# A change to a kernel

A Trainium2 kernel in raw Bass. Each change is traced through the code before it is run; then its result is given, and at the end why.

## The inputs

From the reference program:

~~~python
kernel_name = 'mk_hybrid_d2_jaxref_r8_c460b9'
~~~

The reference program's inputs, by name, type and shape:

~~~text
L0_attn_a_x: float32 [1, 2048, 256]
L0_attn_a_Wq: float32 [256, 256]
L0_attn_a_Wk: float32 [256, 256]
L0_attn_a_Wv: float32 [256, 256]
L0_attn_a_Wo: float32 [256, 256]
L0_attn_b_Wq: float32 [256, 256]
L0_attn_b_Wk: float32 [256, 256]
L0_attn_b_Wv: float32 [256, 256]
L0_attn_b_Wo: float32 [256, 256]
L0_ffn_w_gate: float32 [1024, 256]
L0_ffn_w_up: float32 [1024, 256]
L0_ffn_w_down: float32 [256, 1024]
L1_attn_a_W_attn: float32 [256, 768]
L1_attn_a_W_proj: float32 [256, 256]
L1_attn_a_lambda_q1: float32 [256]
L1_attn_a_lambda_k1: float32 [256]
L1_attn_a_lambda_q2: float32 [256]
L1_attn_a_lambda_k2: float32 [256]
L1_attn_b_Wkv: float32 [256, 64]
L1_attn_b_Wkup: float32 [64, 256]
L1_attn_b_Wvup: float32 [64, 256]
L1_attn_b_Wq: float32 [256, 256]
L1_attn_b_Wqr: float32 [256, 64]
L1_attn_b_Wkr: float32 [64, 64]
L1_attn_b_Wo: float32 [256, 256]
L1_ffn_weight: float32 [256, 256]
L1_ffn_scale: float32 [256]
~~~

## The kernel

This version passes the check below. Parts that the changes do not touch are left out, as marked.

~~~python
from contextlib import ExitStack
import numpy as np
import concourse.bass as bass
from concourse import mybir
F32 = mybir.dt.float32
F32R = mybir.dt.float32r
BF16 = mybir.dt.bfloat16
I32 = mybir.dt.int32
ALU = mybir.AluOpType
ACT = mybir.ActivationFunctionType
AX = mybir.AxisListType
P = 128
T, D, HID = 2048, 256, 1024
H, DH = 16, 16
NB = T // P
CH = 512
NC = T // CH
BPC = CH // P
KD = D // P
# ... lines 20 to 26 left out
ROPE = 64
LATENT = 64
LN_EPS = 1e-5
EPS = 1e-7
LOWEST = -3.0e38
# ... lines 32 to 48 left out
    def next(self):
        self.k += 1
        return self.base + self.k
class Layer:
    def __init__(self, name, causal, zeros, rope, sem):
        self.name, self.causal, self.zeros, self.rope = name, causal, zeros, rope
# ... lines 55 to 77 left out
        self.pieces = []
# ... lines 79 to 87 left out
        self.slot_free = [s(f"slot_free{i}") for i in range(SLOTS)]
# ... lines 89 to 102 left out
        for step in self.steps:
# ... lines 104 to 111 left out
        steps, left = self.steps[:at + 1] + [("hand",)], list(pieces)
        for step in self.steps[at + 1:]:
# ... lines 114 to 120 left out
        self.steps = steps
        self.pieces = [x for x in pieces if x]
    def diagonal(self, u):
        _, c, sb, off = self.units[u]
        return self.causal and sb >= BPC * c
    def plan(self):
        width = lambda u: (CH - self.units[u][3]) / CH
        ones, done_at, turned = [], [], None
        values = [] if self.causal else [(0.0, ("val", n, i)) for n in range(NB // 2) for i in range(2)]
# ... lines 130 to 143 left out
        done_at.append(sum(x[0] for x in ones))
# ... lines 145 to 159 left out
        whole = run
# ... lines 161 to 171 left out
        steps, late, run, given, at = [], [], 0.0, 0.0, 0
        rests = list(REST_ORDER) if self.zeros else []
        for cost, step in twos:
# ... lines 175 to 194 left out
            if step[0] == "pv" and step[1] in self.chunk_last:
                assert not late
                cell = self.chunk_last.index(step[1])
                steps.append(("save", cell))
# ... lines 199 to 212 stand in the diff
    ctx = ExitStack()
    with ctx:
# ... lines 215 to 223 left out
        HT = sb("HT", [P, NC, KD, CH])
        ON = HT[:].rearrange("p c k t -> p (c k t)").rearrange("p (b d) -> p b d", d=D)
        VO = sb("VO", [P, NB * H * VW + 2 * DH - VW])
        VALL = VO[:, 0:NB * H * VW].rearrange("p (b h d) -> p b h d", h=H, d=VW)
        VALUES = VALL[:, :, :, 0:DH]
# ... lines 229 to 231 left out
        QF = sb_at("QF", [P, 2 * NP * T], F32, q_at)
        k_at = next_offset()
        KR = sb("KR", [P, 2 * NP * T], F32R)
        KF = sb_at("KF", [P, 2 * NP * T], F32, k_at)
        PF = sb("PF", [P, SETS * HG * CH])
        PT = PF[:].rearrange("p (u j t) -> p u j t", u=SETS, j=HG)
        wa_at = next_offset()
        WA = sb("WA", [P, 6144])
# ... lines 240 to 243 left out
        WC = sb("WC", [P, 3072])
# ... lines 245 to 262 left out
        NW = sb("NW", [P, 8, BPC])
        LAM = sb("LAM", [P, 8])
        QSC = sb("QSC", [P, 1])
        SEL = sb("SEL", [P, 2])
        PS = ctx.enter_context(nc.psum_tensor("PS", [P, 8 * CH], F32))
        bank = lambda b, n=CH, o=0: PS[:, b * CH + o:b * CH + o + n]
# ... lines 269 to 273 left out
        Y2_LOW = QF[:, 3072:4096].rearrange("p (b d) -> p b d", d=D)
        TH = PF[:, 0:1024].rearrange("p (x t) -> p x t", x=2)
        TA = PF[:, 1024:2048].rearrange("p (x t) -> p x t", x=2)
        Y2 = PF[:, 2048:3072].rearrange("p (b d) -> p b d", d=D)
        CUM = PF[:, 2048:4096].rearrange("p (x k t) -> p x k t", x=2, k=KD)
        CKV = PF[0:LATENT, 3072:4096].rearrange("p (x t) -> p x t", x=2)
        VH = PF[:, 4096:5120].rearrange("p (k t) -> p k t", k=KD)
        VS = PF[:, 5120:6144].rearrange("p (x t) -> p x t", x=2)
        STG = [PF[:, o:o + 2 * CH].rearrange("p (i t) -> p i t", i=2) for o in (4096, 5120, 2048, 3072)]
# ... lines 283 to 288 left out
        COS = KF[0:ROPE, 4096:4096 + T]
        SIN = KF[0:ROPE, 4096 + T:4096 + 2 * T]
        RA = WA[0:ROPE, 5120:6144].rearrange("p (x t) -> p x t", x=2)
# ... lines 292 to 299 left out
        W2 = {"q": sq(WC, 0), "o": sq(WC, 512)}
        WN = sq(WC, 1024)
        SCALE = WC[:, 1536:1792]
        WKV = WC[:, 1792:1920].rearrange("p (k n) -> p k n", k=KD)
        WQR = [WC[:, 1920 + 128 * i:2048 + 128 * i].rearrange("p (k n) -> p k n", k=KD) for i in range(2)]
        WKR = [WC[0:LATENT, 2176 + 64 * i:2240 + 64 * i] for i in range(2)]
        WKUP = WC[0:LATENT, 2304:2560]
        WVUP = WC[0:LATENT, 2560:2816]
# ... lines 308 to 327 left out
        rope_tab_in = sem("rope_tab_in")
        const_ready = sem("const_ready")
        gp = sem("gp")
        d_ready, d_free = sem("d_ready"), sem("d_free")
        a_ready, a_free = sem("a_ready"), sem("a_free")
# ... lines 333 to 335 left out
        high_ready = sem("high_ready")
        rope_ready = sem("rope_ready")
        rope_split = sem("rope_split")
# ... lines 339 to 341 left out
        parts_out = [sem(f"parts_out{i}") for i in range(len(STG))]
        k_in = [sem(f"b_k_in{c}") for c in range(NC)]
        q_in = [sem(f"b_q_in{c}") for c in range(NC)]
        n2_ready, n2_tanh = sem("n2_ready"), sem("n2_tanh")
        lam_dots, lam_exp, lam_done = sem("lam_dots"), sem("lam_exp"), sem("lam_done")
# ... lines 347 to 349 left out
        vc = sem("vc")
# ... lines 351 to 359 left out
        HAS_NORM = {"in", "o0", "ffn", "lin", "o1", "hyp", "o2"}
        def with_norms(steps):
            found, pending = [], None
            for k, c in steps:
                found.append((k, c))
                if pending is not None:
                    found.append(("nt", pending))
# ... lines 367 to 381 stand in the diff
        N_TRANSPOSED = 16
# ... lines 383 to 410 stand in the diff
                    use(A_AT, a_used, 4 + len(A_AT) % 4)
# ... lines 412 to 424 stand in the diff
        STACK_DMAS = 16 * 12
        ROW_DMAS = 16 * 8
        ROPE_DMAS = 16 * 8
        PARTS_ORDER = {"p0": [("q", 0), ("q", 1), ("k", 0), ("k", 1)], "p1": [("k", 0), ("q", 0), ("k", 1), ("q", 1)]}
        PARTS_ORDER["p2"] = PARTS_ORDER["p0"]
        STACK_IN = {"a": NC, "b": 0, "c": NC}
        part_at, part_uses = [], [0] * len(STG)
# ... lines 432 to 437 left out
        passed = {n: sem(f"passed_{n}") for n in ("sp", "pool", "dve")}
# ... lines 439 to 441 left out
        def _(sp):
# ... lines 443 to 461 left out
            def stored(n):
                i, uses = part_at[n]
                sp.wait_ge(parts_out[i], 16 * (uses + 1))
            def project_b(c, d0):
                t = slice(c * CH, (c + 1) * CH)
                for i, (w, e) in enumerate(PARTS_ORDER["p1"]):
                    n = parts.next() - 1
                    parts_b[c, w, e] = n
                    sp.wait_ge(d_free, d0 + i + 1)
# ... lines 471 to 475 left out
                if c < NC - 1:
                    load_b("k", c)
            def load_b(w, c):
# ... lines 479 to 485 stand in the diff
                if L.rope:
                    tiles += [(scr_r[w][:, :, t], ROPE) for w in "qk"]
                for i, (dst, rows) in enumerate(tiles):
                    if i == 0 and c > 0:
# ... lines 490 to 496 stand in the diff
                    if (kind, c, i) == ("p0", 1, 0):
                        sp.wait_ge(a_free, wt_done)
                        sp.wait_ge(const_ready, N_CONST)
                    if c > 0:
                        load_chunk(L, c - 1, range(3 * i // len(tiles), 3 * (i + 1) // len(tiles)))
                        if L.rope and i < 4:
                            load_rope(L, c - 1, range(i, i + 1))
                parts_at[L.name, c] = parts.k
# ... lines 505 to 534 left out
            def attention_steps(L):
# ... lines 536 to 543 left out
                for at, step in enumerate(L.steps):
# ... lines 545 to 547 left out
                    if L.rope and step[0] == "max" and L.jobs[step[1]][1] == NP - 1:
                        n = step[1] // NP + AR_RING
                        if len(L.tiles) <= n < n_tiles:
                            for slot, uses in L.taken[at]:
                                sp.wait_ge(L.slot_free[slot], uses)
# ... lines 553 to 556 left out
                    if step[0] == "rope":
                        n = step[1]
# ... lines 559 to 565 stand in the diff
                        if i == 0:
                            if g > 1:
                                sp.wait_ge(L.pv_done, (g - 1) * L.n_group)
                            elif L.zeros:
                                for n in REST_ORDER:
                                    slot, uses = L.slot_at["rest", n][0]
                                    sp.wait_ge(L.slot_free[slot], uses)
# ... lines 573 to 606 left out
            for kind, steps in PROGRAM:
                if steps is None:
                    attention(att[kind])
                    if kind == "A":
# ... lines 611 to 616 left out
                        for i in range(2):
                            for h in range(2):
                                o = half * (h if i == 0 else 1 - h)
                                dst = slice(o, o + half)
                                src = slice(half * h, half * (h + 1))
# ... lines 622 to 640 stand in the diff
        def _(pool):
            g_ = nc.gpsimd
            order = Count()
            def link(ins):
                ins.then_inc(gp, 1)
                pool.wait_ge(gp, order.next())
# ... lines 647 to 676 left out
            def attention_steps(L):
                for step in L.steps:
# ... lines 679 to 692 left out
                    if step[0] == "score" and L.diagonal(step[1]):
                        _, u, q = step
# ... lines 695 to 700 left out
            for kind, steps in PROGRAM:
                if steps is None:
                    L = att[kind]
                    if L.zeros:
                        suffixes()
                        pool.sem_inc(L.rest_used, 2)
# ... lines 707 to 713 stand in the diff
                        for n, w in enumerate(("q", "k")):
                            for i in range(2):
                                dst = W1A[w].rearrange("p k (h i d) -> p k h i d", i=2, d=DH // 2)[:, :, :, i, :]
                                o = (2 * i + n) * half
                                src = WAT[:, :, o:o + half].rearrange("p k (h d) -> p k h d", d=DH // 2)
                                for kk in range(KD):
                                    g_.tensor_copy(dst[:, kk], src[:, kk]).then_inc(perm_done, 1)
        @block.tensor
        def _(pe):
            mm = nc.tensor.matmul
            nd, na = Count(), Count()
            def d_bank():
# ... lines 726 to 731 stand in the diff
                if before:
                    pe.wait_ge(a_free, before)
                return b
            def over_k(dst, left, right, n=KD):
                for k in range(n):
                    ins = mm(dst, left(k), right(k), start=k == 0, stop=k == n - 1)
                return ins
# ... lines 739 to 742 left out
            def weight_transposes():
# ... lines 744 to 751 left out
                for m in range(0, HID // P, 2):
# ... lines 753 to 755 left out
                    ins.then_inc(a_ready, 1)
                for w in ("q", "k", "v", "o"):
                    b = a_bank()
                    for i in range(4):
# ... lines 760 to 766 stand in the diff
                    if j == 0:
                        norm_of[c] = norms.next() - 1
                        pe.wait_ge(norm_ready, norms.k)
                    b = a_bank()
                    for i in range(BPC):
# ... lines 772 to 783 stand in the diff
                    half_rows(j - KD, lambda kk, i: x[:, kk, blk(i)], lambda kk: OUTW[k][:, kk, :], KD, d_bank, d_ready)
                if k in ("hyp", "hypout") and j < KD:
# ... lines 786 to 791 stand in the diff
            def half_rows(h, left, right, n_k, ring, ready):
                b = ring()
                for i in range(2):
                    ins = over_k(bank(b, D, i * D), lambda k: left(k, 2 * h + i), right, n_k)
                ins.then_inc(ready, 1)
            def main(k, c, d0, a0):
                if k == "wt":
# ... lines 799 to 808 stand in the diff
                pe.wait_ge(a_free, HT_AT[norm_of[c]])
                if k in ("p0", "p1"):
                    L, W, _ = PROJ[k]
# ... lines 812 to 815 left out
                    for w, e in PARTS_ORDER[k]:
                        b = d_bank()
# ... lines 818 to 842 stand in the diff
                            b = d_bank()
                            over_k(bank(b), lambda kk: W[:, kk, m * P:(m + 1) * P], ht).then_inc(d_ready, 1)
                    for h in range(BPC // 2):
                        b = d_bank()
                        for i in range(2):
                            for m in range(HID // P):
                                if h == 0 and i == 0:
                                    pe.wait_ge(d_free, d0 + 2 * m + 2)
# ... lines 851 to 878 left out
            def attention(L):
# ... lines 880 to 882 left out
                for at, step in enumerate(L.steps):
# ... lines 884 to 964 left out
                    if step[0] == "pv":
                        u = step[1]
                        g, c, sb_, off = L.units[u]
                        first, last = u in L.chunk_first, u in L.chunk_last
                        if first and u > 0:
                            pe.wait_ge(L.out_saved, g * NC + c)
# ... lines 971 to 974 left out
                        for j in range(HG):
                            ins = mm(PS[32 * j:32 * j + 2 * DH, 7 * CH + off:8 * CH], v_tile(sb_, HG * g + j), PT[:, u % SETS, j, off:CH],
# ... lines 977 to 991 stand in the diff
            sc = nc.scalar
            na, nd = Count(), Count()
            c_tanh, c_v, c_n2 = Count(), Count(), Count()
            def take(dst, src_of, scale=1.0, rows=P):
                n = na.next() - 1
                act.wait_ge(a_ready, n + 1)
                src = src_of(A_AT[n][0])
# ... lines 999 to 1004 stand in the diff
                        for m in range(2):
                            take(w[:, k, m * CH:(m + 1) * CH], bank).then_inc(a_free, 1)
                for m in range(4):
                    take(WDT[:, 2 * m:2 * m + 2, :], lambda b: bank(b).rearrange("p (m d) -> p m d", d=D)).then_inc(a_free, 1)
                for w in ("q", "k", "v", "o"):
                    take(WL[w], lambda b: bank(b).rearrange("p (k e) -> p k e", k=KD)).then_inc(a_free, 1)
            def main(k, c, d0, a0):
                if k == "wt":
                    weight_copies()
                if k == "lin":
                    for e in range(KD):
                        n = c_v.next()
# ... lines 1017 to 1054 stand in the diff
                        act.wait_ge(d_ready, d0 + 2 * m + 1)
                        if n > 2:
# ... lines 1057 to 1067 stand in the diff
                    take(HT[:, c, j, :], bank).then_inc(a_free, 1)
            parts, rope_parts = Count(), Count()
            gates = []
            for kind, steps in PROGRAM:
                if steps is None:
                    L = att[kind]
                    act.sem_inc(L.out_read, 1)
                    for step in L.steps:
# ... lines 1076 to 1093 left out
                        if step[0] == "rest":
                            slot, uses = L.slot_at[step][0]
# ... lines 1096 to 1099 left out
                        if step[0] == "val" and step[2] == 1:
                            b0 = 2 * step[1]
                            take(VALUES[:, b0:b0 + 2].rearrange("p b h d -> p (b h) d"),
                                 lambda b: bank(b).rearrange("p (x d) -> p x d", d=DH)).then_inc(a_free, 1)
                        if step[0] == "piece":
                            piece(*step[1:], low=True)
                        if step[0] == "save":
                            cell = step[1]
                            act.wait_ge(L.pv_done, L.chunk_last[cell] + 1)
# ... lines 1109 to 1116 stand in the diff
            order = Count()
            nd = Count()
            c_tanh, c_parts, c_n2, c_ropes = Count(), Count(), Count(), Count()
# ... lines 1120 to 1124 left out
            def bank_in():
                n = nd.next() - 1
                dve.wait_ge(d_ready, n + 1)
                return D_AT[n][0]
# ... lines 1129 to 1136 left out
            def norm(c):
                n = norms.next() - 1
                link(*[v.bn_stats(ST[:, i, :], X[:, BPC * c + i, :]) for i in range(BPC)])
                link(*[v.bn_aggr(MV[:, i, :], ST[:, i, :]) for i in range(BPC)])
                link(v.tensor_scalar(NW[:, 0, :], MV[:, :, 1], LN_EPS, None, ALU.add))
                rsqrt(NW[:, 1, :], NW[:, 0, :], NW[:, 2, :])
                if n >= 2:
                    dve.wait_ge(a_free, HT_AT[n - 2])
                for i in range(BPC):
                    ins = v.tensor_scalar(lnh(n)[:, i, :], X[:, BPC * c + i, :], MV[:, i, 0:1], NW[:, 1, i:i + 1],
                                          ALU.subtract, ALU.mult)
                ins.then_inc(norm_ready, 1)
            def residual(c, halves=range(2)):
                for h in halves:
# ... lines 1151 to 1153 left out
                    ins.then_inc(d_free, 1)
                    order_x(ins)
            def order_x(ins):
                dve.wait_ge(d_free, nd.k)
            def low_part(rows, n, src, factor):
                dve.wait_ge(high_ready, n + 1)
                stg = STG[part_at[n][0]]
# ... lines 1161 to 1192 stand in the diff
                        bg = bank_in()
                        dve.wait_ge(tanh_ready, n)
                        v.scalar_tensor_tensor(out=TA[:, n % 2, :], in0=TH[:, n % 2, :], scalar=1.0, in1=bank(bg),
                                               op0=ALU.add, op1=ALU.mult).then_inc(d_free, 1)
                        dve.wait_ge(d_free, nd.k)
                        bu = bank_in()
                        v.scalar_tensor_tensor(out=GT[:, m, :], in0=TA[:, n % 2, :], scalar=0.5, in1=bank(bu),
                                               op0=ALU.mult, op1=ALU.mult).then_inc(d_free, 1)
                    residual(c)
                if k == "lin":
                    for e in range(KD):
# ... lines 1204 to 1214 left out
                        ins = v.scalar_tensor_tensor(out=VH[:, e, :], in0=bank(b), scalar=float(D) ** 0.5 / T, in1=CUM[:, c % 2, e, :],
                                                     op0=ALU.mult, op1=ALU.mult)
                        ins.then_inc(d_free, 1)
# ... lines 1218 to 1239 stand in the diff
                    link(v.tensor_tensor(NW[:, 3, :], NW[:, 0, :], NW[:, 1, :], ALU.mult))
                    v.tensor_scalar(NW[:, 4, :], NW[:, 3, :], EPS, None, ALU.max).then_inc(n2_ready, 1)
# ... lines 1242 to 1248 stand in the diff
                    link(v.tensor_scalar(NW[:, 7, :], NW[:, 7, :], EPS, None, ALU.max))
                    link(v.reciprocal(NW[:, 7, :], NW[:, 7, :]))
                    link(v.tensor_scalar(NW[:, 7, :], NW[:, 7, :], MAX_NORM, 1.0, ALU.mult, ALU.min))
                    link(v.tensor_tensor(NW[:, 7, :], NW[:, 7, :], NW[:, 6, :], ALU.mult))
                    done = []
                    for i in range(BPC):
                        x = X[:, BPC * c + i, :]
                        done.append(v.scalar_tensor_tensor(out=x, in0=y2[:, i, :], scalar=NW[:, 7, i:i + 1], in1=x,
                                                           op0=ALU.mult, op1=ALU.add))
                    if k == "hypout":
                        done[-1].then_inc(x_done, 1)
# ... lines 1260 to 1266 stand in the diff
                found = {}
                def clink(ins):
                    ins.then_inc(L.chain, 1)
                    dve.wait_ge(L.chain, chain.next())
                for at, step in enumerate(L.steps):
                    if step[0] in ("mtr", "otr", "rope"):
                        slot, uses = L.slot_at[step][0]
                        dve.wait_ge(L.slot_ready[slot], uses)
# ... lines 1275 to 1363 left out
            def attention(L):
# ... lines 1365 to 1368 left out
                if L.rope:
                    dve.wait_ge(a_free, A_COUNT[L_KEY[L.name]])
                attention_steps(L)
            for kind, steps in PROGRAM:
                if steps is None:
                    if kind == "A":
                        dve.wait_ge(const_ready, N_CONST)
# ... lines 1376 to 1388 stand in the diff
          "L0b_q": "L0_attn_b_Wq", "L0b_k": "L0_attn_b_Wk", "L0b_v": "L0_attn_b_Wv", "L0b_o": "L0_attn_b_Wo",
          "gate": "L0_ffn_w_gate", "up": "L0_ffn_w_up", "down": "L0_ffn_w_down", "attn": "L1_attn_a_W_attn",
# ... lines 1391 to 1411 left out
~~~

## The check

Each version is built for the chip and then run in the instruction-level simulator with its race detector on. The run must end, and the outputs must be finite and agree with the reference within bounds. A version can fail by a data race, a semaphore race, a deadlock, NaN or inf, wrong values, a read of memory that it has not written, or a refusal by the build. The simulator fills memory that was never written with NaN and refuses most reads of bytes that still belong to an earlier tile. The race detector takes semaphore waits and drains, with what follows from them, as order. Queue order serves between TensorE's matmuls and transposes, except in the row-tile case below; on another engine it does not order a compute instruction's write after an earlier compute instruction's read, whatever the distance. It also counts as data races, when nothing orders them, two engines on one PSUM bank and 32-partition quadrant, reads included; two matmuls from different row tiles of one tiling mode into one bank and quadrant; and two Pool instructions in which different Q7 cores both read or both write the same 16 partitions, the cores being counted from each operand's start partition. A wait on an engine's compute instruction covers its earlier compute instructions. Most reads of SBUF or PSUM bytes last written under another tensor's name are refused, padding included.

## Change 1, to the kernel above

~~~diff
--- before.py
+++ after.py
@@ -199,14 +199,36 @@
                 late.append((run + 3.0, ("otr", cell)))
         steps += [x for _, x in ones[at:]]
         self.steps = steps + [x for _, x in late]
-N_PARTS = {"o0": 4, "o1": 4, "o2": 4, "hyp": 3, "hypout": 3, "nt": 2}
+_T, _M, _R, _V = (0, 1), (1, 0), (2, 0), (0, 2)
+PARTS = {"nt": [_T, _T], "p2": [(1, 1), _M, _M, _M, _R, _R, _V]}
+PARTS.update({k: [_T, _T, _M, _M, (0, 0)] for k in ("o0", "o1", "o2")})
+PARTS.update({"hyp": [_M, _M, (0, 0), (0, 0), (0, 0)], "hypout": [_M, _M, (0, 0), (0, 0)]})
 def tail_pieces(o, last, more):
-    whole = lambda k, c, n: [(k, c, j) for j in range(n)]
-    out = lambda c: [(o, c, 0), (o, c, 1), (o, c, 2), None, (o, c, 3), None]
-    hyp = lambda c: [(last, c, 0), None, (last, c, 1), None]
-    return out(0) + out(1) + whole("nt", 0, 2) + hyp(0) + out(2) + [(last, 0, 2)] + whole("nt", 1, 2) + more
-TAIL = {"b": tail_pieces("o1", "hyp", []),
-        "c": tail_pieces("o2", "hypout", [("hypout", 1, 0), None, ("hypout", 1, 1), ("nt", 2, 0), ("nt", 2, 1), ("hypout", 1, 2)])}
+    out = lambda c: [(o, c, 0), (o, c, 1), (o, c, 2), None, (o, c, 3), (o, c, 4)]
+    turn = lambda c: [("nt", c, 0), ("nt", c, 1)]
+    hyp = lambda c: [(last, c, 0), None, (last, c, 1), (last, c, 2)]
+    found = out(0) + out(1) + turn(0) + hyp(0) + out(2) + turn(1)
+    if more:
+        found += [(last, 0, 3)] + hyp(1) + turn(2) + [None, (last, 1, 3)] + hyp(2)
+    return found
+TAIL = {"b": tail_pieces("o1", "hyp", False), "c": tail_pieces("o2", "hypout", True)}
+def among(steps, others):
+    found = []
+    for x in steps:
+        found.append(x)
+        if others:
+            found.append(others.pop(0))
+    return found + others
+def openings():
+    found = [("hyp", 0, 3), ("hyp", 0, 4), ("nt", 2), ("o1", 3, 0), ("o1", 3, 1), ("o1", 3, 2), ("o1", 3, 3), ("nt", 0)]
+    for c in range(NC):
+        p = [("p2", c, j) for j in range(len(PARTS["p2"]))]
+        h = [("hyp", c + 1, j) for j in range(5)] + [("nt", c + 1)] if c + 1 < NC else []
+        if c == 0:
+            h[2:2] = [("o1", 3, 4)]
+            h[4:4] = [("nt", 3)]
+        found += among(p, h)
+    return found
 TAKES = {"max": 2, "mtr": 1, "otr": 1, "rope": 1, "rest": 1}
 def build(nc, a, out):
     nc.disable_value_cache = True
@@ -367,15 +389,16 @@
                 pending = c if k in HAS_NORM else None
             assert pending is None
             return found
-        after_b = [("nt", 2), ("o1", 3), ("nt", 0), ("hyp", 1), ("p2", 0), ("nt", 3), ("hyp", 2), ("nt", 1), ("p2", 1), ("hyp", 3),
-                   ("nt", 2), ("p2", 2), ("nt", 3), ("p2", 3)]
-        after_c = [("o2", 3), ("hypout", 2), ("nt", 3), ("hypout", 3)]
+        def in_parts(steps):
+            return [y for x in steps for y in ([x] if len(x) == 3 or x[0] not in PARTS else [x + (j,) for j in range(len(PARTS[x[0]]))])]
+        after_b = in_parts(openings())
+        after_c = in_parts([("hypout", 2, 3), ("o2", 3), ("nt", 3), ("hypout", 3)])
         start = wave("in", "p0")
         start.insert(start.index(("p0", 0)) + 1, ("wt", 0))
         start.append(("rest", 0))
         middle = wave("o0", "ffn", "lin", "ffn")
         middle = middle[:-1] + [("p1", 0), ("p1", 1)] + middle[-1:] + [("p1", 2), ("p1", 3)] + each("v1")
-        PROGRAM = [("in", with_norms(start)), ("A", None), ("", with_norms(middle)), ("B", None),
+        PROGRAM = [("in", in_parts(with_norms(start))), ("A", None), ("", in_parts(with_norms(middle))), ("B", None),
                    ("", after_b), ("C", None), ("", after_c)]
         OUTW = {"o0": W0["o"], "o1": W1A["o"], "o2": W2["o"], "lin": WL["o"]}
         PROJ = {"p0": (L0, W0, T ** -0.5), "p1": (L1, W1A, None), "p2": (L2, W2, (DH + ROPE) ** -0.5)}
@@ -383,28 +406,32 @@
         TAIL_D, TAIL_A = (0, 1), 2
         BANKS = {"in": (0, 0), "wt": (0, N_TRANSPOSED), "rest": (0, 0), "p0": (4, 2), "p1": (4, 0), "v1": (0, 2), "p2": (8, 3), "o0": (2, 2), "o1": (2, 2), "o2": (2, 2),
                  "ffn": (18, 0), "lin": (6, 2), "hyp": (2, 0), "hypout": (2, 0)}
-        BANKS["nt"] = (0, KD)
         D_COUNT, A_COUNT, D_LAST, HT_AT = {}, {}, {}, []
         D_AT, A_AT, d_used, a_used, NORM_LOW = [], [], {}, {}, []
         def use(at, used, b):
             at.append((b, used.get(b, 0)))
             used[b] = len(at)
+        PART_D = {}
+        def turned_or_normed(k, j, low):
+            if k == "nt" and j == KD - 1:
+                HT_AT.append(len(A_AT))
+            if k in HAS_NORM and j in (None, 4):
+                NORM_LOW.append(low)
         for kind, steps in PROGRAM:
             if steps is None:
                 D_COUNT[kind], A_COUNT[kind], D_LAST[kind] = len(D_AT), len(A_AT), dict(d_used)
                 for k, c, j in att[kind].pieces:
-                    if k == "nt" or k in ("o1", "o2") and j < KD:
+                    d_banks, a_banks = PARTS[k][j]
+                    for _ in range(d_banks):
+                        use(D_AT, d_used, TAIL_D[len(D_AT) % 2])
+                    for _ in range(a_banks):
                         use(A_AT, a_used, TAIL_A)
-                    elif (k, j) not in (("hyp", 2), ("hypout", 2)):
-                        use(D_AT, d_used, TAIL_D[len(D_AT) % 2])
-                    if k == "nt" and j == KD - 1:
-                        HT_AT.append(len(A_AT))
-                    if k in HAS_NORM and j == N_PARTS[k] - 1:
-                        NORM_LOW.append(True)
+                    turned_or_normed(k, j, True)
                 continue
-            for i, (k, c) in enumerate(steps):
-                steps[i] = (k, c, len(D_AT), len(A_AT))
-                d_banks, a_banks = BANKS[k]
+            for i, (k, c, *j) in enumerate(steps):
+                d0, a0 = len(D_AT), len(A_AT)
+                steps[i] = (k, c, *j, d0, a0)
+                d_banks, a_banks = PARTS[k][j[0]] if j else BANKS[k]
                 for _ in range(d_banks):
                     use(D_AT, d_used, len(D_AT) % 4)
                 for _ in range(a_banks):
@@ -412,13 +439,14 @@
                 if k == "wt":
                     wt_done = len(A_AT)
                 if k == "rest":
-                    rest_a0 = steps[i][3]
+                    rest_a0 = a0
                 if (k, c) == ("v1", 0):
-                    v1_a0 = steps[i][3]
-                if k == "nt":
-                    HT_AT.append(len(A_AT))
-                if k in HAS_NORM:
-                    NORM_LOW.append(False)
+                    v1_a0 = a0
+                if k in ("p0", "p1"):
+                    PART_D[k, c] = [d0 + n for n in range(4)]
+                if k == "p2":
+                    PART_D.setdefault((k, c), []).extend(range(d0, len(D_AT)))
+                turned_or_normed(k, j[0] if j else None, False)
         lnh = lambda n: (LNH_LOW if NORM_LOW[n] else LNH)[:, n % 2]
         L_KEY = {"a": "A", "b": "B", "c": "C"}
         block = ctx.enter_context(nc.Block())
@@ -479,7 +507,7 @@
                 stored(parts_b[c, w, 0])
                 load_stacks(L1, 0, 0, slice(c * CH, (c + 1) * CH), range(3), (w,), {"q": q_in, "k": k_in}[w][c])
             parts_b = {}
-            def project(kind, c, d0):
+            def project(kind, c):
                 L = PROJ[kind][0]
                 t = slice(c * CH, (c + 1) * CH)
                 tiles = [(scr[L.name, w][:, e * P:(e + 1) * P, t], P) for w, e in PARTS_ORDER[kind]]
@@ -490,7 +518,7 @@
                         parts_in_dram(L, c - 1)
                     n = parts.next() - 1
                     if rows == P:
-                        sp.wait_ge(d_free, d0 + i + 1)
+                        sp.wait_ge(d_free, PART_D[kind, c][i] + 1)
                     else:
                         sp.wait_ge(rope_split, rope_parts.next())
                     store(n, dst, rows)
@@ -559,7 +587,7 @@
                         tb, i, s0, w = L.tiles[n]
                         sp.wait_ge(ar_made, n + 1)
                         sp.dma_start(scr_ar[tb, :, s0:s0 + w], AR[n % AR_RING][:, 0:w]).then_inc(ar_out[n % AR_RING], 16)
-                    if step[0] == "piece" and step[1:] == ("hypout", step[2], 2):
+                    if step[0] == "piece" and step[1:] == ("hypout", step[2], 3):
                         write_out(step[2])
                     if step[0] == "pv" and step[1] in stacks:
                         g, i = stacks[step[1]]
@@ -622,19 +650,19 @@
                                 sp.dma_start(WQR[i][:, :, dst], km(a["qr"])[:, :, src]).then_inc(w2_in, 16)
                                 sp.dma_start(WKR[i][:, dst], a["kr"][:, src]).then_inc(w2_in, 16)
                     continue
-                for k, c, d0, a0 in steps:
+                for k, c, *j, d0, a0 in steps:
                     if (k, c) == ("p1", 0):
                         sp.wait_ge(l1w_free, 1)
                         sp.dma_start(WAT, km(a["attn"])).then_inc(w1_in, 16)
-                    if (k, c) == ("p2", 0):
+                    if (k, c, *j) == ("p2", 0, 0):
                         sp.wait_ge(L1.pv_done, L1.n_unit)
                         sp.dma_start(COS, a["cos"]).then_inc(rope_tab_in, 16)
                         sp.dma_start(SIN, a["sin"]).then_inc(rope_tab_in, 16)
                     if k == "p1":
                         project_b(c, d0)
-                    elif k in PROJ:
-                        project(k, c, d0)
-                    if k == "hypout":
+                    elif k in PROJ and j in ([], [0]):
+                        project(k, c)
+                    if k == "hypout" and j == [3]:
                         write_out(c)
             sp.wait_ge(out_dma, 16 * NC)
         @block.gpsimd
@@ -707,7 +735,7 @@
                         pool.sem_inc(L.rest_ready, 4)
                     attention_steps(L)
                     continue
-                for k, c, d0, a0 in steps:
+                for k, c, *j, d0, a0 in steps:
                     if (k, c) == ("p1", 0):
                         pool.wait_ge(w1_in, 16)
                         half = D // 2
@@ -726,6 +754,8 @@
                 b, before = D_AT[nd.next() - 1]
                 if before:
                     pe.wait_ge(d_free, before)
+                if b in held:
+                    pe.wait_ge(*held.pop(b))
                 return b
             def a_bank():
                 b, before = A_AT[na.next() - 1]
@@ -760,7 +790,7 @@
                         ins = nc.tensor.transpose(bank(b, P, i * P), NATL[w][:, i % 2, (i // 2) * P:(i // 2 + 1) * P], IDF[:])
                     ins.then_inc(a_ready, 1)
             norms = Count()
-            norm_of, turned_at = {}, {}
+            norm_of, turned_at, latent_at, held = {}, {}, {}, {}
             def piece(k, c, j, low=False):
                 blk = lambda i: slice(i * P, (i + 1) * P)
                 if k == "nt":
@@ -772,12 +802,15 @@
                         ins = nc.tensor.transpose(bank(b, P, i * P), lnh(norm_of[c])[:, i, j * P:(j + 1) * P], IDF[:])
                     ins.then_inc(a_ready, 1)
                 if k in ("o0", "o1", "o2") and j < KD:
+                    if (j, c) == (0, NC - 1):
+                        for x in sorted(held):
+                            pe.wait_ge(*held.pop(x))
                     b = a_bank()
                     for i in range(BPC):
                         ins = nc.tensor.transpose(bank(b, P, i * P), ON[:, BPC * c + i, j * P:(j + 1) * P], IDF[:])
                     ins.then_inc(a_ready, 1)
                     turned_at[c] = na.k
-                if k in ("o0", "o1", "o2") and j >= KD:
+                if k in ("o0", "o1", "o2") and KD <= j < 2 * KD:
                     if j == KD:
                         pe.wait_ge(a_free, turned_at[c])
                     x = OT_LOW if low else OT[:, c % 2]
@@ -786,6 +819,32 @@
                     if j == 0:
                         pe.wait_ge(a_free, HT_AT[norm_of[c]])
                     half_rows(j, lambda kk, i: HT[:, c, kk, blk(i)], lambda kk: WN[:, kk, :], KD, d_bank, d_ready)
+                if k == "p2":
+                    W = W2
+                    ht = lambda kk: HT[:, c, kk, :]
+                    if j == 0:
+                        pe.wait_ge(a_free, HT_AT[norm_of[c]])
+                        b = a_bank()
+                        over_k(bank(b)[0:LATENT], lambda kk: WKV[:, kk, :], ht).then_inc(a_ready, 1)
+                        latent_at[c] = na.k
+                    if j < 2:
+                        b = d_bank()
+                        over_k(bank(b), lambda kk: W["q"][:, kk, j * P:(j + 1) * P], ht).then_inc(d_ready, 1)
+                    if j == 2:
+                        pe.wait_ge(a_free, latent_at[c])
+                    if j in (2, 3):
+                        b, e = d_bank(), j - 2
+                        mm(bank(b), WKUP[:, e * P:(e + 1) * P], CKV[:, c % 2, :], start=True, stop=True).then_inc(d_ready, 1)
+                    if j == 4:
+                        for i in range(2):
+                            b = d_bank()
+                            over_k(bank(b)[0:ROPE], lambda kk: WQR[i][:, kk, :], ht).then_inc(d_ready, 1)
+                    if j == 5:
+                        for i in range(2):
+                            b = d_bank()
+                            mm(bank(b)[0:ROPE], WKR[i], CKV[:, c % 2, :], start=True, stop=True).then_inc(d_ready, 1)
+                    if j == 6:
+                        token_major(lambda kk, i: CKV[:, c % 2, blk(i)], lambda kk: WVUP, 1, a_bank, a_ready)
             def token_major(left, right, n_k, ring, ready, wide=2):
                 for h in range(BPC // 2):
                     half_rows(h, left, right, n_k, ring, ready)
@@ -799,10 +858,6 @@
                     weight_transposes()
                     return
                 if k in ("rest", "v1", "in"):
-                    return
-                if k in N_PARTS:
-                    for j in range(N_PARTS[k]):
-                        piece(k, c, j)
                     return
                 ht = lambda kk: HT[:, c, kk, :]
                 blk = lambda i: slice(i * P, (i + 1) * P)
@@ -818,25 +873,6 @@
                         over_k(bank(b), lambda kk: W[w][:, kk, e * P:(e + 1) * P], ht).then_inc(d_ready, 1)
                     if k == "p0":
                         token_major(lambda kk, i: HT[:, c, kk, blk(i)], lambda kk: W["v"][:, kk, :], KD, a_bank, a_ready)
-                if k == "p2":
-                    L, W, _ = PROJ[k]
-                    b = a_bank()
-                    over_k(bank(b)[0:LATENT], lambda kk: WKV[:, kk, :], ht).then_inc(a_ready, 1)
-                    latent_done = na.k
-                    for e in range(KD):
-                        b = d_bank()
-                        over_k(bank(b), lambda kk: W["q"][:, kk, e * P:(e + 1) * P], ht).then_inc(d_ready, 1)
-                    pe.wait_ge(a_free, latent_done)
-                    for e in range(KD):
-                        b = d_bank()
-                        mm(bank(b), WKUP[:, e * P:(e + 1) * P], CKV[:, c % 2, :], start=True, stop=True).then_inc(d_ready, 1)
-                    for i in range(2):
-                        b = d_bank()
-                        over_k(bank(b)[0:ROPE], lambda kk: WQR[i][:, kk, :], ht).then_inc(d_ready, 1)
-                    for i in range(2):
-                        b = d_bank()
-                        mm(bank(b)[0:ROPE], WKR[i], CKV[:, c % 2, :], start=True, stop=True).then_inc(d_ready, 1)
-                    token_major(lambda kk, i: CKV[:, c % 2, blk(i)], lambda kk: WVUP, 1, a_bank, a_ready)
                 if k == "ffn":
                     for m in range(HID // P):
                         for W in (WGT, WUT):
@@ -977,15 +1013,21 @@
                                      start=first, stop=last, tile_position=(0, 32 * j), skip_group_check=True)
                         ins.then_inc(L.pv_done, 1)
                 for slot, uses in L.taken[-1]:
-                    pe.wait_ge(L.slot_free[slot], uses)
+                    if L.pieces:
+                        held[slot] = (L.slot_free[slot], uses)
+                    else:
+                        pe.wait_ge(L.slot_free[slot], uses)
                 pe.wait_ge(L.out_saved, NG * NC)
             pe.wait_ge(const_ready, 1)
             for kind, steps in PROGRAM:
                 if steps is None:
                     attention(att[kind])
                     continue
-                for k, c, d0, a0 in steps:
-                    main(k, c, d0, a0)
+                for k, c, *j, d0, a0 in steps:
+                    if j:
+                        piece(k, c, *j)
+                    else:
+                        main(k, c, d0, a0)
             assert (nd.k, na.k) == (len(D_AT), len(A_AT))
         @block.scalar
         def _(act):
@@ -999,6 +1041,11 @@
                 if scale == 1.0:
                     return sc.copy(dst, src)
                 return sc.mul(dst, src, scale)
+            def value_copies(c):
+                for h in range(2):
+                    b0 = BPC * c + 2 * h
+                    take(VALUES[:, b0:b0 + 2].rearrange("p b h d -> p (b h) d"),
+                         lambda b: bank(b).rearrange("p (x d) -> p x d", d=DH)).then_inc(a_free, 1)
             def weight_copies():
                 for w in (WGT, WUT):
                     for k in range(KD):
@@ -1017,38 +1064,16 @@
                         if n > 2:
                             act.wait_ge(v_used, n - 2)
                         take(VS[:, n % 2, :], bank).then_inc(a_free, 1)
-                if k in N_PARTS:
-                    for j in range(N_PARTS[k]):
-                        piece(k, c, j)
-                if k == "p2":
-                    take(CKV[:, c % 2, :], lambda b: bank(b)[0:LATENT]).then_inc(a_free, 1)
                 if k == "rest":
                     act.wait_ge(lam_dots, 1)
                     sc.activation(LAM[:, 2:4], LAM[:, 4:6], ACT.Exp).then_inc(lam_exp, 1)
-                if k in ("p0", "p1", "p2"):
-                    L, W, scale = PROJ[k]
-                    for i, (w, e) in enumerate(PARTS_ORDER[k]):
-                        if (w, scale, c, e) == ("q", None, 0, 0):
-                            act.wait_ge(lam_done, 1)
-                        factor = 1.0 if w == "k" else QSC[:] if scale is None else float(scale)
-                        x, uses = part_at[parts.next() - 1]
-                        if uses:
-                            act.wait_ge(parts_out[x], 16 * uses)
-                        act.wait_ge(d_ready, d0 + i + 1)
-                        sc.activation(STG[x][:, 0, :].bitcast(F32R), bank(D_AT[d0 + i][0]), ACT.Copy, scale=factor).then_inc(high_ready, 1)
-                    if L.rope:
-                        for _ in "qk":
-                            n = parts.next() - 1
-                            x, uses = part_at[n]
-                            act.wait_ge(parts_out[x], 16 * uses)
-                            act.wait_ge(rope_ready, rope_parts.next())
-                            sc.copy(STG[x][0:ROPE, 0, :].bitcast(F32R), TH[0:ROPE, n % 2, :]).then_inc(high_ready, 1)
+                if k in ("p0", "p1"):
+                    for i in range(4):
+                        high_part(k, c, i)
                     if (k, c) == ("p0", 0):
                         act.wait_ge(const_ready, N_CONST)
-                    for h in range(0 if k == "p1" else 2):
-                        b0 = BPC * c + 2 * h
-                        take(VALUES[:, b0:b0 + 2].rearrange("p b h d -> p (b h) d"),
-                             lambda b: bank(b).rearrange("p (x d) -> p x d", d=DH)).then_inc(a_free, 1)
+                    if k == "p0":
+                        value_copies(c)
                 if k == "ffn":
                     for m in range(HID // P):
                         n = c_tanh.next()
@@ -1057,11 +1082,36 @@
                             act.wait_ge(d_free, gates[n - 3])
                         gates.append(d0 + 2 * m + 1)
                         sc.activation(TH[:, n % 2, :], bank(D_AT[d0 + 2 * m][0]), ACT.Tanh, scale=0.5).then_inc(tanh_ready, 1)
+            def high_part(k, c, i):
+                L, W, scale = PROJ[k]
+                w, e = PARTS_ORDER[k][i]
+                if (w, scale, c, e) == ("q", None, 0, 0):
+                    act.wait_ge(lam_done, 1)
+                factor = 1.0 if w == "k" else QSC[:] if scale is None else float(scale)
+                stg = staging()
+                n = PART_D[k, c][i]
+                act.wait_ge(d_ready, n + 1)
+                sc.activation(stg[:, 0, :].bitcast(F32R), bank(D_AT[n][0]), ACT.Copy, scale=factor).then_inc(high_ready, 1)
+            def staging():
+                x, uses = part_at[parts.next() - 1]
+                if uses:
+                    act.wait_ge(parts_out[x], 16 * uses)
+                return STG[x]
             def piece(k, c, j, low=False):
+                if k == "p2" and j == 0:
+                    take(CKV[:, c % 2, :], lambda b: bank(b)[0:LATENT]).then_inc(a_free, 1)
+                if k == "p2" and j < 4:
+                    high_part(k, c, j)
+                if k == "p2" and j in (4, 5):
+                    stg = staging()
+                    act.wait_ge(rope_ready, rope_parts.next())
+                    sc.copy(stg[0:ROPE, 0, :].bitcast(F32R), TH[0:ROPE, j % 2, :]).then_inc(high_ready, 1)
+                if k == "p2" and j == 6:
+                    value_copies(c)
                 if k in ("o0", "o1", "o2") and j < KD:
                     x = OT_LOW if low else OT[:, c % 2]
                     take(x[:, j, :], bank, 1.0 - LAMBDA_INIT if k == "o1" else 1.0).then_inc(a_free, 1)
-                if k in ("hyp", "hypout") and j == N_PARTS[k] - 1:
+                if k in ("hyp", "hypout") and j == 3:
                     act.wait_ge(n2_ready, c_n2.next())
                     sc.activation(NW[:, 5, :], NW[:, 4, :], ACT.Tanh).then_inc(n2_tanh, 1)
                 if k == "nt":
@@ -1109,8 +1159,11 @@
                             act.wait_ge(L.out_read, cell + 1)
                             sc.copy(OS[:], bank(7)).then_inc(L.out_saved, 1)
                     continue
-                for k, c, d0, a0 in steps:
-                    main(k, c, d0, a0)
+                for k, c, *j, d0, a0 in steps:
+                    if j:
+                        piece(k, c, *j)
+                    else:
+                        main(k, c, d0, a0)
         @block.vector
         def _(dve):
             v = nc.vector
@@ -1161,32 +1214,9 @@
                 return v.scalar_tensor_tensor(out=stg[0:rows, 1, :].bitcast(F32R), in0=src, scalar=factor,
                                               in1=stg[0:rows, 0, :], op0=ALU.mult, op1=ALU.subtract)
             def main(k, c, d0, a0):
-                if k in PROJ:
-                    L, W, scale = PROJ[k]
-                    for w, e in PARTS_ORDER[k]:
-                        b = bank_in()
-                        factor = 1.0 if w == "k" else QSC[:] if scale is None else float(scale)
-                        low_part(P, c_parts.next() - 1, bank(b), factor).then_inc(d_free, 1)
-                    if L.rope:
-                        if c == 0:
-                            dve.wait_ge(rope_tab_in, 32)
-                        t = slice(c * CH, (c + 1) * CH)
-                        for w in "qk":
-                            s = float(scale) if w == "q" else 1.0
-                            n = c_parts.next() - 1
-                            for i, tab in enumerate((COS, SIN)):
-                                b = bank_in()
-                                v.scalar_tensor_tensor(out=RA[:, i, :], in0=bank(b)[0:ROPE], scalar=s, in1=tab[:, t],
-                                                       op0=ALU.mult, op1=ALU.mult).then_inc(d_free, 1)
-                            dve.wait_ge(d_free, nd.k)
-                            if c_ropes.k >= 2:
-                                dve.wait_ge(rope_split, c_ropes.k - 1)
-                            v.tensor_tensor(TH[0:ROPE, n % 2, :], RA[:, 0, :], RA[:, 1, :], ALU.add).then_inc(rope_ready, 1)
-                            low_part(ROPE, n, TH[0:ROPE, n % 2, :], 1.0).then_inc(rope_split, 1)
-                            dve.wait_ge(rope_split, c_ropes.next())
-                if k in N_PARTS:
-                    for j in range(N_PARTS[k]):
-                        piece(k, c, j)
+                if k in ("p0", "p1"):
+                    for i in range(4):
+                        next_low(k, i)
                 if k == "ffn":
                     for m in range(HID // P):
                         n = c_tanh.next()
@@ -1218,22 +1248,49 @@
                     residual(c)
                     if c == NC - 1:
                         v.tensor_copy(NW[:, 6, 0:1], ONE[:]).then_inc(l1w_free, 1)
+            y2_at = {}
+            tail_y2 = {x[:2] for t in TAIL.values() for x in t if x and x[0] in ("hyp", "hypout")}
+            def next_low(k, i):
+                w, e = PARTS_ORDER[k][i]
+                scale = PROJ[k][2]
+                b = bank_in()
+                factor = 1.0 if w == "k" else QSC[:] if scale is None else float(scale)
+                low_part(P, c_parts.next() - 1, bank(b), factor).then_inc(d_free, 1)
             def piece(k, c, j, low=False):
-                if k in ("o0", "o1", "o2") and j >= KD:
+                if k == "p2" and j < 4:
+                    next_low(k, j)
+                if k == "p2" and j in (4, 5):
+                    if (c, j) == (0, 4):
+                        dve.wait_ge(rope_tab_in, 32)
+                    t = slice(c * CH, (c + 1) * CH)
+                    s = float(PROJ[k][2]) if j == 4 else 1.0
+                    n = c_parts.next() - 1
+                    for i, tab in enumerate((COS, SIN)):
+                        b = bank_in()
+                        v.scalar_tensor_tensor(out=RA[:, i, :], in0=bank(b)[0:ROPE], scalar=s, in1=tab[:, t],
+                                               op0=ALU.mult, op1=ALU.mult).then_inc(d_free, 1)
+                    dve.wait_ge(d_free, nd.k)
+                    if c_ropes.k >= 2:
+                        dve.wait_ge(rope_split, c_ropes.k - 1)
+                    v.tensor_tensor(TH[0:ROPE, j % 2, :], RA[:, 0, :], RA[:, 1, :], ALU.add).then_inc(rope_ready, 1)
+                    low_part(ROPE, n, TH[0:ROPE, j % 2, :], 1.0).then_inc(rope_split, 1)
+                    dve.wait_ge(rope_split, c_ropes.next())
+                if k in ("o0", "o1", "o2") and KD <= j < 2 * KD:
                     residual(c, (j - KD,))
-                    if j == N_PARTS[k] - 1:
-                        norm(c)
-                if k not in ("hyp", "hypout"):
+                if k in HAS_NORM and j == 4:
+                    norm(c)
+                if k not in ("hyp", "hypout") or j == 4:
                     return
-                y2 = Y2_LOW if low else Y2
+                y2 = Y2_LOW if (k, c) in tail_y2 else Y2
                 if j < 2:
                     if (k, c, j) == ("hyp", 0, 0):
                         dve.wait_ge(w2_in, 16 * 15)
                     b = bank_in()
                     v.tensor_tensor(y2[:, 2 * j:2 * j + 2, :], bank(b).rearrange("p (b d) -> p b d", d=D),
                                     SCALE.unsqueeze(1).to_broadcast([P, 2, D]), ALU.mult).then_inc(d_free, 1)
-                if j == 1:
-                    dve.wait_ge(d_free, nd.k)
+                    y2_at[c] = nd.k
+                if j == 2:
+                    dve.wait_ge(d_free, y2_at[c])
                     link(*[v.tensor_tensor_reduce(out=JUNK[:, i * D:(i + 1) * D], in0=y2[:, i, :], in1=y2[:, i, :], scale=1.0, scalar=0.0,
                                                   op0=ALU.mult, op1=ALU.add, accum_out=NW[:, 0, i:i + 1]) for i in range(BPC)])
                     rsqrt(NW[:, 1, :], NW[:, 0, :], NW[:, 2, :])
@@ -1242,7 +1299,7 @@
                     dve.wait_ge(n2_ready, c_n2.next())
                     link(v.tensor_scalar(NW[:, 6, :], NW[:, 4, :], EPS, None, ALU.add))
                     link(v.reciprocal(NW[:, 6, :], NW[:, 6, :]))
-                if j == 2:
+                if j == 3:
                     dve.wait_ge(n2_tanh, c_n2.k)
                     link(v.tensor_tensor(NW[:, 6, :], NW[:, 5, :], NW[:, 6, :], ALU.mult))
                     link(v.tensor_tensor(NW[:, 7, :], NW[:, 3, :], NW[:, 6, :], ALU.mult))
@@ -1260,7 +1317,6 @@
                         dve.wait_ge(x_done, c + 1)
                     else:
                         link(*done)
-                        norm(c)
             def attention_steps(L):
                 chain = Count()
                 junk = [None, None]
@@ -1376,13 +1432,15 @@
                         lambdas()
                     attention(att[kind])
                     continue
-                for k, c, d0, a0 in steps:
+                for k, c, *j, d0, a0 in steps:
                     if k == "in":
                         dve.wait_ge(x_ins[c], 16)
                         norm(c)
+                    elif j:
+                        piece(k, c, *j)
                     else:
                         main(k, c, d0, a0)
-                        if k in ("ffn", "lin"):
+                        if k in HAS_NORM:
                             norm(c)
     return nc
 _NAMES = {"x": "L0_attn_a_x", "L0a_q": "L0_attn_a_Wq", "L0a_k": "L0_attn_a_Wk", "L0a_v": "L0_attn_a_Wv", "L0a_o": "L0_attn_a_Wo",
~~~

### Trace

1. Hunks in order.
- `PARTS` replaces `N_PARTS`, giving (D banks, A banks) per part. `tail_pieces` and `openings` fix the new order: hyp gets five parts, o0/o1/o2 five, p2 seven, and the norm becomes a part.
- The program builder: `in_parts` and `turned_or_normed` feed `D_AT`, `A_AT`, `HT_AT` and `NORM_LOW`, and `PART_D` keeps D indices of the projections.
- SP: `project` runs once per chunk, at part 0, waiting on `PART_D`. `write_out` moves to hypout part 3.
- Pool: step unpacking only.
- PE: `held` postpones the slot waits at attention's end, and p2 moves into `piece`.
- ACT: `high_part`, `staging` and `value_copies`.
- DVE: `next_low`, p2 parts, `y2_at`, `tail_y2`, and norm at part 4.

2. Bank counts against consumers. p2 declares (1,1), (1,0)×3, (2,0)×2, (0,2), so 8 D and 3 A, as in the old `"p2": (8, 3)`. PE part 0 takes one A and one D. Parts 1 to 3 take one D each, parts 4 and 5 two each, and part 6 takes two A through `token_major`. DVE takes one bank in each of parts 0 to 3 and two in 4 and 5. ACT takes one A in part 0 and two in part 6. `PART_D["p2", c]` collects eight indices, and SP and ACT use only the first four. With hyp D banks between them the indices are not consecutive, which is why SP now uses `PART_D[kind, c][i] + 1`. The counts agree.

3. Does norm order still match transpose order? DVE norms after B starts: o1 chunk 0, 1, 2 in the tail, then hyp 0 (part 4), o1 3 (part 4), hyp 1, hyp 2, hyp 3. PE nt order: 0, 1, then 2, 0, then 3, 1, 2, 3. `among` for c = 0 gives p0,h0,p1,h1,p2,(o1,3,4),p3,h2,p4,(nt,3),p5,h3,p6,h4,(nt,1). So nt 3 follows its norm and precedes hyp 1's norm. Each norm waits `HT_AT[n - 2]`; o1 3's norm waits for nt 2, and hyp 1's for hyp 0's nt, both issued earlier. `NORM_LOW` is appended at the same part 4, in the same sequence. No cycle appears.

4. Are the NW rows overwritten between hyp parts 2 and 3? In the tail, hyp 0 part 2 leaves rows 3, 4 and 6 live, and o1 2's norm then writes rows 0, 1 and 2. Part 3 reads 3, 5 and 6 and writes 7. At c = 0, o1 3's norm comes before hyp 1 part 2. Row 4, which ACT reads, is next written after DVE has passed `n2_tanh`. These rows do not meet.

5. Y2 choice. `tail_y2` holds hyp 0 and hypout 0, 1, 2, so hyp 0 part 3 in the main section still reads `Y2_LOW`. In the C tail, hypout 0 part 3 precedes hypout 1 part 0 and DVE waits `x_done >= c + 1` between them, ordering the write after the reads. Part 2 waits `y2_at[c]`. SP's later loads into QF follow waits on `d_free` increments that DVE issues after hyp 0 part 3, where those loads come from p2 chunk 1 onward.

6. hyp 0 part 4 now writes `LNH` directly after attention B. Could PV still be reading that memory? LNH's location is not printed. DVE's last otr waits for `slot_ready`. The exact PE waits before that transpose are left out, but the transpose needs the saved last cell, which ACT copies after `pv_done`. That chain orders the PV reads before the norm.

7. RoPE parts. TH is indexed by `j % 2` instead of `n % 2`. Parts before p2 number 32 and each p2 chunk adds 6, so n for parts 4 and 5 is even and odd: the same slots. `low_part` waits `high_ready`, which is ACT's copy out of TH, and the `rope_split` wait covers DVE's own reads of TH and RA. The RA rewrite in part 5 is covered.

8. Could the interleaving deadlock? Between hyp 1 parts 2 and 3, ACT must do p2 part 4, nt 3 and p2 part 5. DVE issues the matching parts 4 and 5 before waiting `n2_tanh`, and the norm for nt 3 was issued before hyp 1 part 2. PE's bank waits point backwards in the same order. CKV chunk c is ready through `latent_at[c]`. It runs through.

9. The removed wait. Formerly PE waited every `L.slot_free` of `L.taken[-1]` before leaving attention. Now, with pieces, they go to `held`. They are met in `d_bank` only `if b in held`, or all together at (o?, 3, 0). For C, the first PE work after attention is (o2, 3, 0), so all are met before ON is read and before any A bank. For B, `("nt", 2)` comes first, and `a_bank` has no look at `held`. Which banks does nt 2 take?

10. Counting A entries, taking `wave` to give four chunks each: start 16 + 8 + 8 = 32; middle 8 (o0) + 8 (lin) + 32 (nt) = 48; v1 8; tail B 2+2+2+2+2 = 10. That is 98, so nt 2 takes `4 + 98 % 4` = 6, then 7. Bank 7 is covered by `pe.wait_ge(L.out_saved, NG * NC)`.

11. Bank 6: who may still touch it? Score banks are read by exp before their PV, and `out_saved` of the last cell follows every PV, so those reads are finished. What can remain is the last otr, which DVE reads out of its slot after the last save. If slots number banks and that slot is 6, PE's transposes for nt 2 would meet DVE on one bank and quadrant, which the Trainium skill's PSUM page states is an error, not something the chip arbitrates. nt 2's `norm_ready` wait refers to an older norm and gives no order. The slot allocation is left out. Which banks the slots take is not printed, so a collision is neither shown nor ruled out.

12. Bank 2, tail A and later main D: before o1 3's first D bank PE waits `a_free >= turned_at[3]`, which covers all earlier A copies. Banks 0 and 1 follow `d_used`. Bank 3, if held, was met at (o1, 3, 0). Closed.

13. Weighing. Counts, norm order, NW rows, Y2 and RoPE buffers all close. The riskiest new access is nt 2's write of bank 6 before the held waits. For score readers the `out_saved` wait closes it; only a last otr placed in slot 6 would leave a PSUM conflict, and no printed line puts it there. The forecast is a pass, with a data race as the main alternative.

Verdict before the run: it passes the check (chance of passing: 66 in 100).

### Result

The version passed the check.

## Why change 1 passed

A near version failed with a data race:

~~~text
RaceCondition: Single-core race (core 0)
WRITE(NW) without proper synchronization with prior op READ(NW) which is Activation instruction #1484, but this WRITE is only synchronized with Activation instructions through #1482.
Prior Instruction I-22009 : ACT Activation wait:S[n2_ready]>=5 out=[dt.float32@NW_set+20:[[32, 128], [1, 4]]] in=[dt.float32@NW_set+16:[[32, 128], [1, 4]], 0, 1, 0] func=ActivationFunctionType.Tanh  update:S[n2_tanh]++1
[cut]
~~~

From that version to this one:

~~~diff
--- before.py
+++ after.py
@@ -210,5 +210,5 @@
     found = out(0) + out(1) + turn(0) + hyp(0) + out(2) + turn(1)
     if more:
-        found += hyp(1) + [(last, 0, 3)] + turn(2) + hyp(2) + [(last, 1, 3)]
+        found += [(last, 0, 3)] + hyp(1) + turn(2) + [None, (last, 1, 3)] + hyp(2)
     return found
 TAIL = {"b": tail_pieces("o1", "hyp", False), "c": tail_pieces("o2", "hypout", True)}
~~~

The place most easily broken is row 4 of `NW`. Part 2 of a hyp or hypout chunk writes it with `v.tensor_scalar(NW[:, 4, :], ...).then_inc(n2_ready, 1)`. ScalarE reads it in part 3 with `sc.activation(NW[:, 5, :], NW[:, 4, :], ACT.Tanh)`. The wait that directly orders VectorE after that read is part 3's `dve.wait_ge(n2_tanh, c_n2.k)`, so each chunk's part 3 must precede the next chunk's part 2.

The near version put `hyp(1)` before `(last, 0, 3)` and `hyp(2)` before `(last, 1, 3)`. Its message fits: the ACT read is at offset 16, row 4 at four values a row, under `n2_ready` at least 5. The four hyp chunks make four increments, so the fifth is hypout 0. The unordered WRITE is likely hypout 1's part 2 write of row 4; the message names no instruction for it.

Here `[(last, 0, 3)] + hyp(1)` and `(last, 1, 3)] + hyp(2)` put the wait first. After the attentions, `("hyp", 0, 3)` and `("hypout", 2, 3)` open the lists, and inside `openings()` each hyp chunk finishes before the next begins. A norm in between writes rows 0, 1 and 2 only. The rule, that a semaphore must order the write after another engine's read, comes from the check and the message.

On a chip. No chip run of this version is shown, and a pass in the simulator leaves that open.

The trace in hindsight. The forecast was right. Step 13 weighed mainly bank 6; the point on which the near version failed is met in step 4, with "is next written after DVE has passed `n2_tanh`", though it walked hyp chunks only; the C-tail order that proves it appears in step 5, for Y2. Step 4's list of rows is incomplete: part 3 does not only write row 7, it also rewrites row 6 (`NW[:, 6, :], NW[:, 5, :], NW[:, 6, :]`), which changes nothing here since the waits in `link` order these VectorE accesses and a norm does not touch row 6. Recounted: 32 + 48 + 8 + 10 = 98, so nt 2 takes banks 6 and 7; 16 + 16 = 32 parts precede p2. Step 6 rests on the unprinted place of `LNH` and left-out PE waits; step 5 on the left-out load targets; step 10 on the left-out `wave`; step 11 on the left-out slot allocation. The pass shows that the simulator found no conflict for nt 2 on bank 6 and no race on `LNH`; it does not say which unseen line gives the order.

To carry over. When one step is split into parts and other chunks' parts are interleaved, list each scratch row that stays live between parts and check that the part holding the other engine's completion wait comes before the next chunk's write of that row.
